# A change to a kernel

A Trainium2 kernel in raw Bass. Each change is traced through the code before it is run; then its result is given, and at the end why.

## The inputs

From the reference program:

~~~python
kernel_name = 'mk_xattn_seq_d1_seqx_r2_015b94'
~~~

The reference program's inputs, by name, type and shape:

~~~text
x: float32 [2, 2048, 640]
ctx_2048: float32 [2, 77, 1024]
L0_xattn_Wq: float32 [640, 640]
L0_xattn_Wk: float32 [640, 1024]
L0_xattn_Wv: float32 [640, 1024]
L0_xattn_Wk_ip: float32 [640, 1024]
L0_xattn_Wv_ip: float32 [640, 1024]
L0_xattn_Wo: float32 [640, 640]
L0_xattn_bo: float32 [640]
~~~

## The kernel

This version passes the check below. Parts that the changes do not touch are left out, as marked.

~~~python
import numpy as np
from contextlib import ExitStack
import concourse.bass as bass
from concourse import mybir
F32 = mybir.dt.float32
F32R = mybir.dt.float32r
F16 = mybir.dt.float16
ALU = mybir.AluOpType
ACT = mybir.ActivationFunctionType
AX_X = mybir.AxisListType.X
HEADS = 20
P = 128
TB = 512
def xattn_kernel(nc, x, ctx, wq, wk, wv, wo, bo, out):
    NB, _, G, _ = x.shape
    C = G * P
    HG = HEADS // G
    D = C // HEADS
    CC = ctx.shape[1]
    BL = ctx.shape[2]
    B = 2
    L = BL // B
    BPB = NB // B
    NU = NB * G
    TT = TB // P
    SCALE = float(D) ** -0.5
    TINY = 1e-30
    UP = 2.0 ** 15
    WARM_UP = 8
    RS = 3
    ROW_STEP = P // D
    def exists(t):
        return not isinstance(t, int) or 0 <= t < NB
    def shift(t, g, n):
        return t + (g + n) // G, (g + n) % G
    def nth(t, g):
        return t * G + g
    def slot_uses(t, g):
        return t * len(range(g % RS, G, RS)) + g // RS + 1
    def slot_before(t, g):
        back = next(n for n in range(1, 2 * G) if (g - n) % G % RS == g % RS)
        return shift(t, g, -back)
    def out_tiles(t, g):
        if isinstance(t, int):
            if (t, g) == (NB - 1, G - 2):
                return [(NB - 2, G - 3), (NB - 2, G - 2)]
            if (t, g) == (NB - 1, G - 1):
                return [(NB - 2, G - 1)]
            if t >= NB or (t, g) < (1, 1):
                return []
        return [(t - 1, g - 1) if g >= 1 else (t - 2, G - 1)]
    def filling(t, g):
        return isinstance(t, int) and t * G + g <= G
    def value_group(t, g):
        return (nth(t, g) + 1,) if isinstance(t, int) and -1 <= nth(t, g) < G - 1 else ()
    def query_group(t, g):
        return (nth(t, g) + 2,) if isinstance(t, int) and 0 <= nth(t, g) < G - 2 else ()
    def wo_chunks(t, g):
        return {0: (0, 1, 2), 1: (3, 4)}.get(g, ()) if isinstance(t, int) and t == 0 else ()
    def wo_top_at(t, g):
        return {(0, 1): (0, 1), (0, 2): (2, 3), (0, 3): (4,)}.get((t, g), ()) if isinstance(t, int) else ()
    def wo_scale_at(t, g):
        return {(0, 4): (0, 1), (1, 0): (2, 3), (1, 1): (4,)}.get((t, g), ()) if isinstance(t, int) else ()
    def is_scaling(t, g):
        return isinstance(t, int) and (t, g) == (0, G - 1)
    def term_rows(term):
        return slice(1 + term, P, ROW_STEP)
    def is_last(t):
        return isinstance(t, int) and t == NB - 1
    def has_next(t):
        return not isinstance(t, int) or 0 <= t < NB - 1
    def x_split_at(t, g):
        return t + 1 if g == 2 and has_next(t) else None
    def wo_split_at(t, g):
        return {(0, 4): (0, 1), (1, 1): (2, 3, 4)}.get((t, g), ()) if isinstance(t, int) else ()
    def attn_split_at(t, g):
        if isinstance(t, int) and (t, g) == (NB - 1, G - 1):
            return NB - 1, (0, 1, 2)
        if isinstance(t, int) and t == NB:
            return NB - 1, (3, 4) if g == 0 else ()
        return (t - 1, range(G)) if g == 0 and exists(t - 1) else (t, ())
    def run(engine, step, first, end):
        for g in (G - 2, G - 1):
            step(-1, g)
        for t in range(first):
            for g in range(G):
                step(t, g)
        with engine.Fori(first, end) as t:
            for g in range(G):
                step(t, g)
        for t in range(end, NB):
            for g in range(G):
                step(t, g)
        step(NB, 0)
    LOOP = (2, NB - 2)
    LOOP_PE = (BPB + 1, NB - 1)
    FIRST_DVE, FIRST_POOL = (0, 2), (1, 3, 4)
    LAST_DVE, LAST_POOL = (1, 3), (0, 2, 4)
    with ExitStack() as stack:
        def sb(name, shape, dt, into=stack):
            return into.enter_context(nc.sbuf_tensor(name, shape, dt))
        def sem(name):
            return stack.enter_context(nc.semaphore(name))
        def sems(name, n):
            return [sem(f"{name}{i}") for i in range(n)]
        wq_hi = sb("wq_hi", [P, G, C], F32R)
        with ExitStack() as start_up:
# ... lines 108 to 111 left out
        wo_lo = sb("wo_lo", [P, G, C], F16)
        tops = sb("tops", [P, G + 1], F32)
        sums = sb("sums", [P, G + 1], F32)
        ups = sb("ups", [P, G + 1], F32)
        v_rel = sb("v_rel", [P, G], F32)
        out_scale = sb("out_scale", [P, G], F32)
        all_ones = sb("all_ones", [P, P], F32)
        k_packed = sb("k_packed", [P, HG, G, BL], F32R)
        head_mask = sb("head_mask", [P, HG], F32)
        k_diag = sb("k_diag", [P, G, B, HG * L], F32R)
        v_hi = sb("v_hi", [L, B, C], F16)
        v_lo = sb("v_lo", [L, B, C], F16)
# ... lines 124 to 132 left out
        q_lo = sb("q_lo", [P, RS, TB], F32R)
        q_packed = sb("q_packed", [P, RS, HG, TB], F32R)
        mx = sb("mx", [P, RS, HG, TT], F32)
        mxT = sb("mxT", [HG * TT, RS, P], F32R)
        with ExitStack() as start_up:
            wk_sb = sb("wk_sb", [P, CC, C], F32, start_up)
            k_hi = sb("k_hi", [P, G, BL], F32R, start_up)
            k_lo = sb("k_lo", [P, G, BL], F32R, start_up)
        p_f = sb("p_f", [L, HG, TB], F32)
        p_hi = sb("p_hi", [L, HG, TB], F16)
        p_lo = sb("p_lo", [L, HG, TB], F16)
        rden_t = sb("rden_t", [P, TB // D], F32)
        rden = sb("rden", [P, TB], F32)
        attn = sb("attn", [P, G, TB], F32)
        with ExitStack() as start_up:
            wv_sb = sb("wv_sb", [P, G, CC * P], F32, start_up)
            ctx_sb = sb("ctx_sb", [P, CC, BL], F32, start_up)
            vT = sb("vT", [P, BL], F32, start_up)
        attn_hi = sb("attn_hi", [P, G, TB], F16)
        attn_lo = sb("attn_lo", [P, G, TB], F16)
        x_res = sb("x_res", [P, RS, TB], F32)
        out_sb = sb("out_sb", [P, RS, TB], F32)
        def bank(name):
            return stack.enter_context(nc.psum_tensor(name, [P, 512], F32))
        ps_q, ps_o, ps_pv, ps_den = bank("ps_q"), bank("ps_o"), bank("ps_pv"), bank("ps_den")
        ps_s = [bank("ps_s0"), bank("ps_s1")]
        ps_m = [bank("ps_m0"), bank("ps_m1")]
        ps_mT = ps_m[0][0:HG * TT, 512 - P:512]
        ps_k = [ps_s[0], ps_s[1], ps_pv, ps_den, ps_o]
        ps_v, ps_vt = ps_o[:, 0:BL], ps_o[0:L, 512 - B * P:512]
        ps_sum = ps_o[:, 0:G + 1]
        ps_last = [ps_q, ps_m[0], ps_m[1], ps_o, ps_s[0]]
        def out_bank(t, k):
            if is_last(t):
                return ps_last[k]
            return ps_q if isinstance(t, int) and (t, k) == (NB - 2, G - 2) else ps_o
        bias_in, ctx_in = sem("bias_in"), sems("ctx_in", CC // 2)
        wq_in, wo_in, x_in = sems("wq_in", G), sems("wo_in", G), sems("x_in", G)
        wk_in, wv_in = sems("wk_in", CC), sems("wv_in", G)
        kpack_in, q_cleared = sem("kpack_in"), sem("q_cleared")
        wq_hi_done, wq_lo_done = sem("wq_hi_done"), sem("wq_lo_done")
        wo_hi_done, wo_lo_done, wo_scaled = sem("wo_hi_done"), sem("wo_lo_done"), sem("wo_scaled")
        ones_done, tops_done, summed, scale_done = sem("ones_done"), sem("tops_done"), sem("summed"), sem("scale_done")
        rescaled, res_done, last_biased = sem("rescaled"), sem("res_done"), sem("last_biased")
        warm_ready = sem("warm_ready")
        zero_done, ident_done, mask_done, const_done = sem("zero_done"), sem("ident_done"), sem("mask_done"), sem("const_done")
        kproj_done, khi_done, klo_done, diag_done = sem("kproj_done"), sem("khi_done"), sem("klo_done"), sem("diag_done")
        vproj_done, vscale_done, vT_done = sem("vproj_done"), sem("vscale_done"), sem("vT_done")
        vtr_done, vhi_done, vlo_done = sem("vtr_done"), sem("vhi_done"), sem("vlo_done")
        xhi_done, xlo_dve, xlo_pool = sem("xhi_done"), sem("xlo_dve"), sem("xlo_pool")
        q_chunks, qhi_done, qlo_done = sem("q_chunks"), sem("qhi_done"), sem("qlo_done")
        pack_in = sems("pack_in", RS)
        PACK = 16 * (3 + 1)
        ms_done, max_done, mT_done, mT_copied = sem("ms_done"), sem("max_done"), sem("mT_done"), sem("mT_copied")
        s_done, pf_done, phi_done = sem("s_done"), sem("pf_done"), sem("phi_done")
        plo_done = sem("plo_done")
        pv_done, den_done, inv_done = sem("pv_done"), sem("den_done"), sem("inv_done")
        rden_done, norm_done = sem("rden_done"), sem("norm_done")
        ahi_done, alo_dve, alo_pool = sem("ahi_done"), sem("alo_dve"), sem("alo_pool")
        o_chunks, outs_done = sem("o_chunks"), sem("outs_done")
        res_in, out_in = sems("res_in", RS), sems("out_in", RS)
        last_done, last_in = sem("last_done"), sem("last_in")
        block = stack.enter_context(nc.Block())
        @block.sync
        def _(sp):
            def load_x(t, chunks):
                for c in chunks:
                    if exists(t - 1):
                        sp.wait_ge(q_chunks, G * nth(t - 1, 0) + c + 1)
                    sp.dma_start(x_f[:, c, :], x[t, :, c, :]).then_inc(x_in[c], 16)
# ... lines 203 to 206 left out
            def load_w(g):
                sp.dma_start(wq_sb[:, g, :], wq[:, g, :]).then_inc(wq_in[g], 16)
                if g == 0:
                    load_x(0, range(G))
                    sp.dma_start(bias[:, :], bo).then_inc(bias_in, 16)
                sp.dma_start(wv_sb[:, g, :], wv[:, g, :]).then_inc(wv_in[g], 16)
# ... lines 213 to 222 left out
            def load_max(t, g):
                sp.wait_ge(mT_copied, nth(t, g) + 1)
                sp.dma_start(q_packed[0:1, g % RS, :, :].bitcast(F32).rearrange("o i (a c) -> o (i a) c", c=P),
                             mxT[:, g % RS, :].bitcast(F32)).then_inc(pack_in[g % RS], 16)
            def pack_q(t, g):
                for terms, src, done in (((2, 0), q_hi, qhi_done), ((1,), q_lo, qlo_done)):
                    sp.wait_ge(done, nth(t, g) + 1)
                    for term in terms:
                        sp.dma_start(q_packed[term_rows(term), g % RS, :, :].bitcast(F32),
                                     src[:, g % RS, :].bitcast(F32)).then_inc(pack_in[g % RS], 16)
            def step(t, g):
                if exists(shift(t, g, 1)[0]):
                    load_max(*shift(t, g, 1))
                if isinstance(t, int) and nth(t, g) in (-1, 0):
                    load_w(nth(t, g) + G - 1)
                xt = t + 2 if g == G - 1 else t + 1
                if exists(xt) and not (isinstance(xt, int) and xt == 0):
                    load_x(xt, {G - 1: (0, 1), 0: (2, 3), 1: (4,)}.get(g, ()))
                for c in wo_chunks(t, g):
                    sp.dma_start(wo_sb[:, c, :], wo[:, c, :]).then_inc(wo_in[c], 16)
                if exists(shift(t, g, 2)[0]):
                    pack_q(*shift(t, g, 2))
            run(sp, step, *LOOP)
        @block.gpsimd
        def _(pool):
# ... lines 248 to 256 left out
            nc.gpsimd.memset(ones[:, :], 1.0).then_inc(const_done, 1)
            nc.gpsimd.memset(all_ones[:, :], 1.0).then_inc(ones_done, 1)
            def x_low(t, chunks):
                for c in chunks:
                    pool.wait_ge(xhi_done, G * t + c + 1)
                    nc.gpsimd.tensor_tensor(x_lo[:, c, :], x_f[:, c, :], x_hi[:, c, :].bitcast(F32),
                                            ALU.subtract).then_inc(xlo_pool, 1)
            def p_low(t, g, i):
                pool.wait_ge(phi_done, HG * nth(t, g) + i + 1)
                pool.wait_ge(pf_done, HG * nth(t, g) + i + 1)
                if exists(shift(t, g, -1)[0]):
                    pool.wait_ge(pv_done, nth(t, g))
                nc.gpsimd.tensor_tensor(p_lo[:, i, :], p_f[:, i, :], p_hi[:, i, :],
                                        ALU.subtract).then_inc(plo_done, 1)
            def attn_low(t, chunks):
                for c in chunks:
                    pool.wait_ge(ahi_done, G * t + c + 1)
                    nc.gpsimd.tensor_tensor(attn_lo[:, c, :], attn[:, c, :], attn_hi[:, c, :],
                                            ALU.subtract).then_inc(alo_pool, 1)
            x_low(0, FIRST_POOL)
            def wq_low(c):
                pool.wait_ge(wq_hi_done, c + 1)
                pool.wait_ge(wq_lo_done, c)
                nc.gpsimd.tensor_tensor(wq_lo[:, c, :], wq_sb[:, c, :], wq_hi[:, c, :].bitcast(F32),
                                        ALU.subtract).then_inc(wq_lo_done, 1)
            wq_low(1)
            def wo_low(c):
                pool.wait_ge(wo_hi_done, c + 1)
                nc.gpsimd.tensor_tensor(wo_lo[:, c, :], wo_sb[:, c, :], wo_hi[:, c, :],
                                        ALU.subtract).then_inc(wo_lo_done, 1)
# ... lines 287 to 305 left out
        def _(act):
            def x_high(t, chunks):
                for c in chunks:
                    act.wait_ge(x_in[c], 16 * (t + 1))
                    if exists(t - 1):
                        act.wait_ge(q_chunks, G * nth(t - 1, G - 1) + c + 1)
                    nc.scalar.copy(x_hi[:, c, :], x_f[:, c, :]).then_inc(xhi_done, 1)
            def start_k():
                for g in range(G):
                    act.wait_ge(kproj_done, g + 1)
                    nc.scalar.copy(k_hi[:, g, :], ps_k[g][:, 0:BL]).then_inc(khi_done, 1)
            def diagonal_k(b, heads):
                act.wait_ge(mask_done, 1)
                act.wait_ge(khi_done, G)
                for i in heads:
                    nc.scalar.mul(k_diag[:, :, b, L * i:L * (i + 1)],
                                  k_hi[:, :, L * b:L * (b + 1)].bitcast(F32),
                                  head_mask[:, i:i + 1]).then_inc(diag_done, 1)
            def w_high(w_in, w_sb, w_hi, done, chunks):
                for c in chunks:
                    act.wait_ge(w_in[c], 16)
                    nc.scalar.copy(w_hi[:, c, :], w_sb[:, c, :]).then_inc(done, 1)
            def wo_high(groups):
                for k in groups:
                    act.wait_ge(wo_scaled, k + 1)
                    nc.scalar.copy(wo_hi[:, k, :], wo_sb[:, k, :]).then_inc(wo_hi_done, 1)
            def v_high(g):
                act.wait_ge(vtr_done, B * (g + 1))
                nc.scalar.copy(v_hi[:, :, P * g:P * (g + 1)],
                               ps_vt.rearrange("l (b c) -> l b c", b=B)).then_inc(vhi_done, 1)
            def q_high(t, g):
                act.wait_ge(q_chunks, G * (nth(t, g) + 1))
                if exists(slot_before(t, g)[0]):
                    act.wait_ge(s_done, HG * (nth(*slot_before(t, g)) + 1))
                nc.scalar.copy(q_hi[:, g % RS, :], ps_q[:, :]).then_inc(qhi_done, 1)
            def attn_high(t, chunks):
                for c in chunks:
                    act.wait_ge(norm_done, G * t + c + 1)
                    if isinstance(t, int) and t == 0 and c < G - 1:
                        act.wait_ge(rescaled, c + 1)
                    if exists(t - 1):
                        act.wait_ge(o_chunks, G * nth(t - 1, G - 1) + c + 1)
                    nc.scalar.copy(attn_hi[:, c, :], attn[:, c, :]).then_inc(ahi_done, 1)
            def exponentials(t, g, i):
                act.wait_ge(s_done, HG * nth(t, g) + i + 1)
                if exists(shift(t, g, -1)[0]):
                    act.wait_ge(plo_done, HG * (nth(t, g) - 1) + i + 1)
                nc.scalar.activation(p_f[:, i, :], ps_s[i % 2][0:L, :], ACT.Exp,
                                     scale=SCALE).then_inc(pf_done, 1)
                if exists(shift(t, g, -1)[0]):
                    act.wait_ge(pv_done, nth(t, g))
                nc.scalar.activation(p_hi[:, i, :], ps_s[i % 2][0:L, :], ACT.Exp,
                                     scale=SCALE).then_inc(phi_done, 1)
            def copy_max(t, g):
                act.wait_ge(mT_done, nth(t, g) + 1)
                if exists(slot_before(t, g)[0]):
                    act.wait_ge(s_done, HG * (nth(*slot_before(t, g)) + 1))
                nc.scalar.copy(mxT[:, g % RS, :], ps_mT).then_inc(mT_copied, 1)
            def load_residual(t, k):
                if is_last(t):
                    return
                if exists(slot_before(t, k)[0]):
                    act.wait_ge(outs_done, nth(*slot_before(t, k)) + 1)
                act.dma_start(x_res[:, k % RS, :], x[t, :, k, :]).then_inc(res_in[k % RS], 16)
            def add_bias(t, k):
                act.wait_ge(res_in[k % RS], 16 * slot_uses(t, k))
                nc.scalar.add(x_res[:, k % RS, :], x_res[:, k % RS, :], bias[:, k:k + 1]).then_inc(res_done, 1)
            def add_last_bias(k):
                act.wait_ge(xlo_pool, G * NB - len(FIRST_DVE))
                nc.scalar.add(x_f[:, k, :], x_f[:, k, :], bias[:, k:k + 1]).then_inc(last_biased, 1)
            def store(t, k):
                act.wait_ge(outs_done, nth(t, k) + 1)
                if is_last(t):
                    act.dma_start(out[t, k], x_f[:, k, :]).then_inc(last_in, 16)
                    return
                act.dma_start(out[t, k], out_sb[:, k % RS, :]).then_inc(out_in[k % RS], 16)
            w_high(wq_in, wq_sb, wq_hi, wq_hi_done, (0,))
            x_high(0, range(G))
            start_k()
            diagonal_k(0, range(HG))
            act.wait_ge(bias_in, 16)
            w_high(wq_in, wq_sb, wq_hi, wq_hi_done, (1,))
            def step(t, g):
# ... lines 389 to 399 left out
                attn_high(at, [c for c in (0, 1) if c in chunks])
                if exists(t):
                    exponentials(t, g, 2)
                for v in value_group(t, g) if exists(t) else ():
                    v_high(v)
                if exists(shift(t, g, 1)[0]):
                    copy_max(*shift(t, g, 1))
                for v in value_group(t, g) if not exists(t) else ():
                    v_high(v)
                if exists(t):
                    exponentials(t, g, 3)
                attn_high(at, [c for c in (2, 3) if c in chunks])
                for tile in out_tiles(*shift(t, g, 1)):
                    load_residual(*tile)
                attn_high(at, [c for c in (4,) if c in chunks])
                if xt is not None:
                    x_high(xt, range(0, 4))
                if exists(shift(t, g, 2)[0]):
                    q_high(*shift(t, g, 2))
                if xt is not None:
                    x_high(xt, (4,))
                w_high(wq_in, wq_sb, wq_hi, wq_hi_done, query_group(*shift(t, g, 1)))
                if isinstance(t, int) and t == 0 and g <= 1:
                    diagonal_k(1, range(HG // 2 * g, HG // 2 * (g + 1)))
                wo_high(wo_split_at(t, g))
            run(act, step, *LOOP)
            for k in range(G):
                store(NB - 1, k)
            for i in range(RS):
                act.wait_ge(out_in[i], 16 * (NB - 1) * len(range(i, G, RS)))
            act.wait_ge(last_in, 16 * G)
        @block.vector
        def _(dve):
            def start_k():
                for g in range(G):
                    dve.wait_ge(khi_done, g + 1)
                    nc.vector.tensor_tensor(k_lo[:, g, :], ps_k[g][:, 0:BL], k_hi[:, g, :].bitcast(F32),
                                            ALU.subtract).then_inc(klo_done, 1)
            def wq_low(chunks):
                for c in chunks:
                    dve.wait_ge(wq_hi_done, c + 1)
                    nc.vector.tensor_tensor(wq_lo[:, c, :], wq_sb[:, c, :],
                                            wq_hi[:, c, :].bitcast(F32), ALU.subtract).then_inc(wq_lo_done, 1)
            def scale_v(g):
                dve.wait_ge(vproj_done, g + 1)
                nc.vector.tensor_reduce(v_scale[:, g:g + 1], ps_v, AX_X, ALU.max,
                                        apply_absolute_value=True).then_inc(vscale_done, 1)
                dve.wait_ge(vscale_done, 3 * g + 1)
                nc.vector.tensor_scalar(v_scale[:, g:g + 1], v_scale[:, g:g + 1], TINY, None,
                                        ALU.max).then_inc(vscale_done, 1)
                dve.wait_ge(vscale_done, 3 * g + 2)
                nc.vector.reciprocal(v_inv[:, g:g + 1], v_scale[:, g:g + 1]).then_inc(vscale_done, 1)
                dve.wait_ge(vscale_done, 3 * g + 3)
                nc.vector.tensor_scalar(vT[:, :], ps_v, v_inv[:, g:g + 1], None, ALU.mult).then_inc(vT_done, 1)
            def wo_largest(groups):
                for k in groups:
                    dve.wait_ge(wo_in[k], 16)
                    nc.vector.tensor_reduce(tops[:, k:k + 1], wo_sb[:, k, :], AX_X, ALU.max,
                                            apply_absolute_value=True).then_inc(tops_done, 1)
            def v_largest():
                dve.wait_ge(vscale_done, 3 * G)
                nc.vector.tensor_reduce(tops[:, G:G + 1], v_scale[:, :], AX_X, ALU.max).then_inc(tops_done, 1)
            def find_scales():
                dve.wait_ge(summed, 1)
                nc.vector.tensor_scalar(sums[:, :], ps_sum, TINY, None, ALU.max).then_inc(scale_done, 1)
                dve.wait_ge(scale_done, 1)
                nc.vector.reciprocal(ups[:, :], sums[:, :]).then_inc(scale_done, 1)
                nc.vector.tensor_scalar(out_scale[:, :], sums[:, 0:G], sums[:, G:G + 1], 1.0 / (UP * UP),
                                        ALU.mult, ALU.mult).then_inc(scale_done, 1)
                dve.wait_ge(scale_done, 3)
                nc.vector.tensor_scalar(v_rel[:, :], v_scale[:, :], ups[:, G:G + 1], UP,
                                        ALU.mult, ALU.mult).then_inc(scale_done, 1)
                dve.wait_ge(scale_done, 4)
            def wo_scale(groups):
                for k in groups:
                    nc.vector.tensor_scalar(wo_sb[:, k, :], wo_sb[:, k, :], ups[:, k:k + 1], UP,
                                            ALU.mult, ALU.mult).then_inc(wo_scaled, 1)
            def rescale(g):
                dve.wait_ge(norm_done, g + 1)
                nc.vector.tensor_scalar(attn[:, g, :], attn[:, g, :], v_rel[:, g:g + 1], None,
                                        ALU.mult).then_inc(rescaled, 1)
            def v_low(g):
                dve.wait_ge(vhi_done, g + 1)
                nc.vector.tensor_tensor(v_lo[:, :, P * g:P * (g + 1)], ps_vt.rearrange("l (b c) -> l b c", b=B),
                                        v_hi[:, :, P * g:P * (g + 1)], ALU.subtract).then_inc(vlo_done, 1)
            def x_low(t, chunks):
                for c in chunks:
                    dve.wait_ge(xhi_done, G * t + c + 1)
                    nc.vector.tensor_tensor(x_lo[:, c, :], x_f[:, c, :], x_hi[:, c, :].bitcast(F32),
                                            ALU.subtract).then_inc(xlo_dve, 1)
            def q_low(t, g):
                dve.wait_ge(qhi_done, nth(t, g) + 1)
                nc.vector.tensor_tensor(q_lo[:, g % RS, :], ps_q[:, :], q_hi[:, g % RS, :].bitcast(F32),
                                        ALU.subtract).then_inc(qlo_done, 1)
            def reduce_max(t, g, tt):
                dve.wait_ge(ms_done, TT * nth(t, g) + tt + 1)
                if exists(slot_before(t, g)[0]):
                    dve.wait_ge(mT_done, nth(*slot_before(t, g)) + 1)
                nc.vector.tensor_reduce(mx[:, g % RS, :, tt],
                                        ps_m[tt % 2][:, 0:HG * L].rearrange("p (h k) -> p h k", k=L),
                                        AX_X, ALU.max).then_inc(max_done, 1)
            def invert_den(t, g):
                dve.wait_ge(pv_done, nth(t, g) + 1)
                nc.vector.transpose(rden[:, :], ps_den[:, :]).then_inc(den_done, 1)
                dve.wait_ge(den_done, nth(t, g) + 1)
                nc.vector.reciprocal(rden_t[:, :], rden[:, 0:TB:D]).then_inc(inv_done, 1)
                dve.wait_ge(inv_done, nth(t, g) + 1)
                nc.vector.transpose(rden[:, :], rden_t[:, :].unsqueeze(2).to_broadcast([P, TB // D, D])
                                    ).then_inc(rden_done, 1)
            def normalise(t, g):
                dve.wait_ge(rden_done, nth(t, g) + 1)
                if exists(t - 1):
                    dve.wait_ge(alo_pool, G * (t - 1) + g + 1)
                if isinstance(t, int) and t == 0 and g < G - 1:
                    nc.vector.tensor_tensor(attn[:, g, :], ps_pv[:, :], rden[:, :], ALU.mult).then_inc(norm_done, 1)
                    return
                nc.vector.scalar_tensor_tensor(attn[:, g, :], ps_pv[:, :], v_rel[:, g:g + 1], rden[:, :],
                                               ALU.mult, ALU.mult).then_inc(norm_done, 1)
            def attn_low(t, c):
                dve.wait_ge(ahi_done, G * t + c + 1)
                nc.vector.tensor_tensor(attn_lo[:, c, :], attn[:, c, :], attn_hi[:, c, :],
                                        ALU.subtract).then_inc(alo_dve, 1)
            def finish_out(t, k):
                if is_last(t):
                    dve.wait_ge(last_done, k + 1)
                    dve.wait_ge(last_biased, k + 1)
                    nc.vector.scalar_tensor_tensor(x_f[:, k, :], out_bank(t, k)[:, :], out_scale[:, k:k + 1],
                                                   x_f[:, k, :], ALU.mult, ALU.add).then_inc(outs_done, 1)
                    return
                dve.wait_ge(o_chunks, G * (nth(t, k) + 1))
                dve.wait_ge(res_done, nth(t, k) + 1)
                if exists(slot_before(t, k)[0]):
                    dve.wait_ge(out_in[k % RS], 16 * slot_uses(*slot_before(t, k)))
                nc.vector.scalar_tensor_tensor(out_sb[:, k % RS, :], out_bank(t, k)[:, :], out_scale[:, k:k + 1],
                                               x_res[:, k % RS, :], ALU.mult, ALU.add).then_inc(outs_done, 1)
            nc.vector.memset(v_hi[:, 0, 0:TB], 1.0).then_inc(warm_ready, 1)
            dve.wait_ge(ident_done, 1)
            nc.vector.tensor_reduce(head_mask[:, :], ident[:, :].rearrange("p (d i) -> p i d", i=HG),
                                    AX_X, ALU.max).then_inc(mask_done, 1)
            wq_low((0,))
            x_low(0, FIRST_DVE)
            start_k()
            def step(t, g):
                at, chunks = attn_split_at(t, g)
                last_t, last_g = shift(t, g, -1)
                if is_last(at) and 3 in chunks:
                    attn_low(at, 3)
                if exists(shift(t, g, 1)[0]):
                    reduce_max(*shift(t, g, 1), 0)
                    reduce_max(*shift(t, g, 1), 1)
                for v in value_group(t, g) if exists(t) else ():
                    scale_v(v)
                if exists(shift(t, g, 1)[0]):
                    reduce_max(*shift(t, g, 1), 2)
                    reduce_max(*shift(t, g, 1), 3)
                for v in value_group(t, g) if not exists(t) else ():
                    scale_v(v)
                for v in value_group(t, g):
                    v_low(v)
                if is_scaling(*shift(t, g, 1)):
                    v_largest()
                if exists(last_t):
                    invert_den(last_t, last_g)
                    normalise(last_t, last_g)
                if is_scaling(t, g):
                    find_scales()
                wo_scale(wo_scale_at(t, g))
                for tile in out_tiles(t, g):
                    finish_out(*tile)
                if is_last(at) and 1 in chunks:
                    attn_low(at, 1)
                if exists(shift(t, g, 2)[0]):
                    q_low(*shift(t, g, 2))
                wo_largest(wo_top_at(t, g))
                if is_scaling(t, g):
                    for k in range(G - 1):
                        rescale(k)
            run(dve, step, *LOOP)
            for k in range(G):
                finish_out(NB - 1, k)
        @block.tensor
        def _(pe):
            def warm_up():
                pe.wait_ge(warm_ready, 1)
                for _ in range(WARM_UP):
                    nc.tensor.matmul(ps_q[:, :], v_hi[:, 0, 0:P], v_hi[:, 0, 0:TB], start=True, stop=True)
            def start_k():
                for c in range(CC):
                    pe.wait_ge(ctx_in[c // 2], 16)
                    pe.wait_ge(wk_in[c], 16)
                    for g in range(G):
                        last = nc.tensor.matmul(ps_k[g][:, 0:BL], wk_sb[:, c, P * g:P * (g + 1)], ctx_sb[:, c, :],
                                                start=(c == 0), stop=(c == CC - 1))
                        if c == CC - 1:
                            last.then_inc(kproj_done, 1)
            def project_v(g, chunks):
                if g == 0:
                    pe.wait_ge(klo_done, G)
                else:
                    pe.wait_ge(vlo_done, g)
                pe.wait_ge(wv_in[g], 16)
                for c in chunks:
                    last = nc.tensor.matmul(ps_v, wv_sb[:, g, P * c:P * (c + 1)], ctx_sb[:, c, :],
                                            start=(c == 0), stop=(c == CC - 1))
                if CC - 1 in chunks:
                    last.then_inc(vproj_done, 1)
            def sum_tops():
                pe.wait_ge(ones_done, 1)
                pe.wait_ge(tops_done, G + 1)
                pe.wait_ge(vlo_done, G)
                nc.tensor.matmul(ps_sum, all_ones[:, :], tops[:, :], start=True, stop=True).then_inc(summed, 1)
            def transpose_v(g):
                pe.wait_ge(ident_done, 1)
                pe.wait_ge(vT_done, g + 1)
                for b in range(B):
                    nc.tensor.transpose(ps_vt[:, P * b:P * (b + 1)], vT[:, L * b:L * (b + 1)],
                                        ident[:, :]).then_inc(vtr_done, 1)
            def project(ps, w_hi, w_lo, a_hi, a_lo, k, chunks, ready, done):
                for c in chunks:
                    ready(c)
                    for n, (w, a) in enumerate(((w_hi, a_hi), (w_lo, a_hi), (w_hi, a_lo))):
                        last = nc.tensor.matmul(ps[:, :], w[:, k, P * c:P * (c + 1)], a[:, c, :],
                                                start=(c == 0 and n == 0), stop=(c == G - 1 and n == 2))
                    last.then_inc(done, 1)
            def wait_x(t, c):
                pe.wait_ge(xhi_done, G * t + c + 1)
                if isinstance(t, int) and t == 0 and c in FIRST_DVE:
                    pe.wait_ge(xlo_dve, FIRST_DVE.index(c) + 1)
                elif isinstance(t, int) and t == 0:
                    pe.wait_ge(xlo_pool, FIRST_POOL.index(c) + 1)
                else:
                    pe.wait_ge(xlo_pool, G * t + c + 1 - len(FIRST_DVE))
            def wait_attn(t, c):
                pe.wait_ge(ahi_done, G * t + c + 1)
                if is_last(t) and c in LAST_DVE:
                    pe.wait_ge(alo_dve, LAST_DVE.index(c) + 1)
                elif is_last(t):
                    pe.wait_ge(alo_pool, G * t + LAST_POOL.index(c) + 1)
                else:
                    pe.wait_ge(alo_pool, G * t + c + 1)
            def project_q(t, g, chunks):
                def ready(c):
                    if isinstance(t, int) and t == 0 and c == 0:
                        pe.wait_ge(wq_hi_done, g + 1)
                        pe.wait_ge(wq_lo_done, g + 1)
                    if g == 0:
                        wait_x(t, c)
                if 0 in chunks and exists(shift(t, g, -1)[0]):
                    pe.wait_ge(qlo_done, nth(t, g))
                project(ps_q, wq_hi, wq_lo, x_hi, x_lo, g, chunks, ready, q_chunks)
            def max_scores(t, g, tt, b):
                if tt == 0:
                    pe.wait_ge(qhi_done, nth(t, g) + 1)
                if tt >= 2:
                    pe.wait_ge(max_done, TT * nth(t, g) + tt - 1)
                elif exists(shift(t, g, -1)[0]):
                    pe.wait_ge(max_done, TT * (nth(t, g) - 1) + tt + 3)
                    pe.wait_ge(mT_copied, nth(t, g))
                nc.tensor.matmul(ps_m[tt % 2][:, 0:HG * L], q_hi[:, g % RS, P * tt:P * (tt + 1)],
                                 k_diag[:, g, b, :], start=True, stop=True).then_inc(ms_done, 1)
            def transpose_max(t, g):
                pe.wait_ge(max_done, TT * (nth(t, g) + 1))
                nc.tensor.transpose(ps_mT, mx[:, g % RS, :, :].rearrange("p i t -> p (i t)"),
                                    ident[:, :]).then_inc(mT_done, 1)
            def scores(t, g, i, b):
                if i == 0:
                    pe.wait_ge(pack_in[g % RS], PACK * slot_uses(t, g))
                if i >= 2 or exists(shift(t, g, -1)[0]):
                    pe.wait_ge(phi_done, HG * nth(t, g) + i - 1)
                nc.tensor.matmul(ps_s[i % 2][0:L, :], k_packed[:, i, g, L * b:L * (b + 1)],
                                 q_packed[:, g % RS, i, :], start=True, stop=True).then_inc(s_done, 1)
            def values(t, g, b):
                def attend(v, p, **flags):
                    for i in range(HG):
                        nc.tensor.matmul(ps_pv[D * i:D * (i + 1), :], v[:, b, P * g + D * i:P * g + D * (i + 1)],
                                         p[:, i, :], tile_position=(0, D * i), **flags)
                def add_up(p, **flags):
                    for i in range(HG):
                        last = nc.tensor.matmul(ps_den[D * i:D * (i + 1), :], ones[:, :], p[:, i, :],
                                                tile_position=(0, D * i), **flags)
                    return last
                pe.wait_ge(phi_done, HG * (nth(t, g) + 1))
                if exists(shift(t, g, -1)[0]):
                    pe.wait_ge(norm_done, nth(t, g))
                attend(v_hi, p_hi, start=True, stop=False)
                attend(v_lo, p_hi, start=False, stop=False)
                add_up(p_hi, start=True, stop=False)
                pe.wait_ge(plo_done, HG * (nth(t, g) + 1))
                attend(v_hi, p_lo, start=False, stop=True)
                add_up(p_lo, start=False, stop=True).then_inc(pv_done, 1)
            def project_out(t, k, chunks):
                def ready(c):
                    if isinstance(t, int) and t == 0 and c == 0:
                        pe.wait_ge(wo_hi_done, k + 1)
                        pe.wait_ge(wo_lo_done, k + 1)
                    if k == 0:
                        wait_attn(t, c)
                if chunks[0] == 0 and out_bank(t, k) is ps_q:
                    pe.wait_ge(qlo_done, NU)
                elif chunks[0] == 0 and exists(shift(t, k, -1)[0]):
                    pe.wait_ge(outs_done, nth(t, k))
                elif chunks[0] == 0:
                    pe.wait_ge(scale_done, 1)
                project(out_bank(t, k), wo_hi, wo_lo, attn_hi, attn_lo, k, chunks, ready, o_chunks)
            def last_tiles(c):
                wait_attn(NB - 1, c)
                for k in range(G):
                    if c == 0 and k == 0:
                        pe.wait_ge(outs_done, nth(NB - 2, G - 1))
                    if c == 0 and k == 1:
                        pe.wait_ge(max_done, TT * NU)
                        pe.wait_ge(mT_copied, NU)
                    if c == 0 and k == 3:
                        pe.wait_ge(outs_done, nth(NB - 1, 0))
                    if c == 0 and k == 4:
                        pe.wait_ge(phi_done, HG * NU)
                    for n, (w, a) in enumerate(((wo_hi, attn_hi), (wo_lo, attn_hi), (wo_hi, attn_lo))):
                        last = nc.tensor.matmul(ps_last[k][:, :], w[:, k, P * c:P * (c + 1)], a[:, c, :],
                                                start=(c == 0 and n == 0), stop=(c == G - 1 and n == 2))
                    if c == G - 1:
                        last.then_inc(last_done, 1)
            warm_up()
            start_k()
            def batch(t):
                return t // BPB if isinstance(t, int) else B - 1
            def fill(t, g):
                max_t, max_g = shift(t, g, 1)
                last_t, last_g = shift(t, g, -1)
                query = shift(t, g, 2)
# ... lines 729 to 731 left out
                if (t, g) == (-1, G - 1):
                    project_v(0, range(0, CC // 2))
                    pe.wait_ge(diag_done, HG)
                    max_scores(max_t, max_g, 0, batch(max_t))
                    max_scores(max_t, max_g, 1, batch(max_t))
                    project_v(0, range(CC // 2, CC))
                    max_scores(max_t, max_g, 2, batch(max_t))
                    max_scores(max_t, max_g, 3, batch(max_t))
                    project_q(*query, (0,))
                    transpose_max(max_t, max_g)
                    project_q(*query, (1,))
                    transpose_v(0)
# ... lines 744 to 747 left out
                if value_group(t, g):
                    max_scores(max_t, max_g, 0, batch(max_t))
                    max_scores(max_t, max_g, 1, batch(max_t))
                if (t, g) == (0, 0):
                    pe.wait_ge(kpack_in, 16 * 3)
                    pe.wait_ge(const_done, 2)
                if exists(t):
                    scores(t, g, 0, batch(t))
                    scores(t, g, 1, batch(t))
                if exists(last_t):
                    pe.wait_ge(vlo_done, nth(t, g))
                    values(last_t, last_g, batch(last_t))
                if not value_group(t, g):
                    max_scores(max_t, max_g, 0, batch(max_t))
                    max_scores(max_t, max_g, 1, batch(max_t))
                project_q(*query, (0,))
                max_scores(max_t, max_g, 2, batch(max_t))
                max_scores(max_t, max_g, 3, batch(max_t))
                scores(t, g, 2, batch(t))
                if is_scaling(t, g):
                    sum_tops()
                for v in value_group(t, g):
                    transpose_v(v)
                if not exists(last_t):
                    project_q(*query, (1,))
                scores(t, g, 3, batch(t))
                if exists(last_t):
                    project_q(*query, (1,))
                transpose_max(max_t, max_g)
                project_q(*query, range(2, G))
            def step(t, g):
                max_t, max_g = shift(t, g, 1)
                last_t, last_g = shift(t, g, -1)
                tiles = out_tiles(t, g)
                if filling(t, g):
                    fill(t, g)
                    return
                if isinstance(t, int) and (t, g) == (1, 1):
                    pe.wait_ge(diag_done, HG * B)
                values(last_t, last_g, batch(last_t))
                if exists(t):
                    scores(t, g, 0, batch(t))
                    scores(t, g, 1, batch(t))
                if exists(max_t):
                    max_scores(max_t, max_g, 0, batch(max_t))
                    max_scores(max_t, max_g, 1, batch(max_t))
                if tiles:
                    project_out(*tiles[0], (0, 1))
                if exists(max_t):
                    max_scores(max_t, max_g, 2, batch(max_t))
                    max_scores(max_t, max_g, 3, batch(max_t))
                if exists(t):
                    scores(t, g, 2, batch(t))
                if tiles:
                    project_out(*tiles[0], (2, 3))
                if exists(t):
                    scores(t, g, 3, batch(t))
                if exists(max_t):
                    transpose_max(max_t, max_g)
                if tiles:
                    project_out(*tiles[0], (4,))
                if exists(shift(t, g, 2)[0]):
                    project_q(*shift(t, g, 2), range(G))
                for tile in tiles[1:]:
                    project_out(*tile, range(G))
                if isinstance(t, int) and (t, g) == (NB - 1, G - 1):
                    last_tiles(0)
                if isinstance(t, int) and t == NB:
# ... lines 816 to 818 left out
def kernel(x, ctx_2048, L0_xattn_Wq, L0_xattn_Wk, L0_xattn_Wv, L0_xattn_Wk_ip, L0_xattn_Wv_ip, L0_xattn_Wo,
# ... lines 820 to 822 left out
    Bn, S, C = x.shape
    _, L, CC = ctx_2048.shape
    G = C // P
    NB = Bn * S // TB
    def w_layout(w):
        w = np.asarray(w)
        return np.ascontiguousarray(w.reshape(w.shape[0], -1, P).transpose(2, 1, 0))
    def heads_inside(w):
        w = np.asarray(w)
        return w.reshape(G, P * HEADS // C, C // HEADS, -1).transpose(0, 2, 1, 3).reshape(w.shape)
    def by_group(w):
        w = w_layout(w)
        return np.ascontiguousarray(w.reshape(P, -1, G, P).transpose(0, 2, 1, 3).reshape(P, G, -1))
# ... lines 836 to 845 left out
    aps = [nc.dram_tensor(f"in_{n}", a.shape, mybir.dt.from_np(a.dtype), kind="ExternalInput").ap()
           for n, a in arrays.items()]
    out = nc.dram_tensor("out", (NB, G, P, TB), F32, kind="ExternalOutput").ap()
# ... lines 849 to 853 left out
~~~

## The check

Each version is built for the chip and then run in the instruction-level simulator with its race detector on. The run must end, and the outputs must be finite and agree with the reference within bounds. A version can fail by a data race, a semaphore race, a deadlock, NaN or inf, wrong values, a read of memory that it has not written, or a refusal by the build. The simulator fills memory that was never written with NaN and refuses most reads of bytes that still belong to an earlier tile.

## Change 1, to the kernel above

~~~diff
--- before.py
+++ after.py
@@ -58,9 +58,9 @@
     def wo_chunks(t, g):
         return {0: (0, 1, 2), 1: (3, 4)}.get(g, ()) if isinstance(t, int) and t == 0 else ()
     def wo_top_at(t, g):
-        return {(0, 1): (0, 1), (0, 2): (2, 3), (0, 3): (4,)}.get((t, g), ()) if isinstance(t, int) else ()
+        return {(0, 0): (0,), (0, 1): (1, 2), (0, 2): (3, 4)}.get((t, g), ()) if isinstance(t, int) else ()
     def wo_scale_at(t, g):
-        return {(0, 4): (0, 1), (1, 0): (2, 3), (1, 1): (4,)}.get((t, g), ()) if isinstance(t, int) else ()
+        return {(0, 3): (0, 1), (1, 0): (2, 3), (1, 1): (4,)}.get((t, g), ()) if isinstance(t, int) else ()
     def is_scaling(t, g):
         return isinstance(t, int) and (t, g) == (0, G - 1)
     def term_rows(term):
@@ -72,7 +72,7 @@
     def x_split_at(t, g):
         return t + 1 if g == 2 and has_next(t) else None
     def wo_split_at(t, g):
-        return {(0, 4): (0, 1), (1, 1): (2, 3, 4)}.get((t, g), ()) if isinstance(t, int) else ()
+        return {(0, 4): (0,), (1, 1): (1, 2, 3), (1, 3): (4,)}.get((t, g), ()) if isinstance(t, int) else ()
     def attn_split_at(t, g):
         if isinstance(t, int) and (t, g) == (NB - 1, G - 1):
             return NB - 1, (0, 1, 2)
@@ -160,7 +160,7 @@
         ps_mT = ps_m[0][0:HG * TT, 512 - P:512]
         ps_k = [ps_s[0], ps_s[1], ps_pv, ps_den, ps_o]
         ps_v, ps_vt = ps_o[:, 0:BL], ps_o[0:L, 512 - B * P:512]
-        ps_sum = ps_o[:, 0:G + 1]
+        ps_wsum, ps_vsum = ps_m[0][:, HG * L:HG * L + G], ps_o[:, 0:1]
         ps_last = [ps_q, ps_m[0], ps_m[1], ps_o, ps_s[0]]
         def out_bank(t, k):
             if is_last(t):
@@ -172,7 +172,8 @@
         kpack_in, q_cleared = sem("kpack_in"), sem("q_cleared")
         wq_hi_done, wq_lo_done = sem("wq_hi_done"), sem("wq_lo_done")
         wo_hi_done, wo_lo_done, wo_scaled = sem("wo_hi_done"), sem("wo_lo_done"), sem("wo_scaled")
-        ones_done, tops_done, summed, scale_done = sem("ones_done"), sem("tops_done"), sem("summed"), sem("scale_done")
+        ones_done, tops_done, scale_done = sem("ones_done"), sem("tops_done"), sem("scale_done")
+        wo_summed, v_summed = sem("wo_summed"), sem("v_summed")
         rescaled, res_done, last_biased = sem("rescaled"), sem("res_done"), sem("last_biased")
         warm_ready = sem("warm_ready")
         zero_done, ident_done, mask_done, const_done = sem("zero_done"), sem("ident_done"), sem("mask_done"), sem("const_done")
@@ -412,6 +413,7 @@
                 for tile in out_tiles(*shift(t, g, 1)):
                     load_residual(*tile)
                 attn_high(at, [c for c in (4,) if c in chunks])
+                wo_high(wo_split_at(t, g))
                 if xt is not None:
                     x_high(xt, range(0, 4))
                 if exists(shift(t, g, 2)[0]):
@@ -421,7 +423,6 @@
                 w_high(wq_in, wq_sb, wq_hi, wq_hi_done, query_group(*shift(t, g, 1)))
                 if isinstance(t, int) and t == 0 and g <= 1:
                     diagonal_k(1, range(HG // 2 * g, HG // 2 * (g + 1)))
-                wo_high(wo_split_at(t, g))
             run(act, step, *LOOP)
             for k in range(G):
                 store(NB - 1, k)
@@ -459,18 +460,25 @@
             def v_largest():
                 dve.wait_ge(vscale_done, 3 * G)
                 nc.vector.tensor_reduce(tops[:, G:G + 1], v_scale[:, :], AX_X, ALU.max).then_inc(tops_done, 1)
-            def find_scales():
-                dve.wait_ge(summed, 1)
-                nc.vector.tensor_scalar(sums[:, :], ps_sum, TINY, None, ALU.max).then_inc(scale_done, 1)
+            def find_wo_scales():
+                dve.wait_ge(wo_summed, 1)
+                nc.vector.tensor_scalar(sums[:, 0:G], ps_wsum, TINY, None, ALU.max).then_inc(scale_done, 1)
                 dve.wait_ge(scale_done, 1)
-                nc.vector.reciprocal(ups[:, :], sums[:, :]).then_inc(scale_done, 1)
+                nc.vector.reciprocal(ups[:, 0:G], sums[:, 0:G]).then_inc(scale_done, 1)
+            def find_v_scale():
+                dve.wait_ge(v_summed, 1)
+                nc.vector.tensor_scalar(sums[:, G:G + 1], ps_vsum, TINY, None, ALU.max).then_inc(scale_done, 1)
+                dve.wait_ge(scale_done, 3)
+                nc.vector.reciprocal(ups[:, G:G + 1], sums[:, G:G + 1]).then_inc(scale_done, 1)
                 nc.vector.tensor_scalar(out_scale[:, :], sums[:, 0:G], sums[:, G:G + 1], 1.0 / (UP * UP),
                                         ALU.mult, ALU.mult).then_inc(scale_done, 1)
-                dve.wait_ge(scale_done, 3)
+                dve.wait_ge(scale_done, 4)
                 nc.vector.tensor_scalar(v_rel[:, :], v_scale[:, :], ups[:, G:G + 1], UP,
                                         ALU.mult, ALU.mult).then_inc(scale_done, 1)
-                dve.wait_ge(scale_done, 4)
+                dve.wait_ge(scale_done, 6)
             def wo_scale(groups):
+                if groups:
+                    dve.wait_ge(scale_done, 2)
                 for k in groups:
                     nc.vector.tensor_scalar(wo_sb[:, k, :], wo_sb[:, k, :], ups[:, k:k + 1], UP,
                                             ALU.mult, ALU.mult).then_inc(wo_scaled, 1)
@@ -551,6 +559,9 @@
                     scale_v(v)
                 if exists(shift(t, g, 1)[0]):
                     reduce_max(*shift(t, g, 1), 2)
+                if is_scaling(*shift(t, g, 1)):
+                    find_wo_scales()
+                if exists(shift(t, g, 1)[0]):
                     reduce_max(*shift(t, g, 1), 3)
                 for v in value_group(t, g) if not exists(t) else ():
                     scale_v(v)
@@ -562,8 +573,10 @@
                     invert_den(last_t, last_g)
                     normalise(last_t, last_g)
                 if is_scaling(t, g):
-                    find_scales()
-                wo_scale(wo_scale_at(t, g))
+                    find_v_scale()
+                if is_scaling(*shift(t, g, -1)):
+                    rescale(2)
+                    rescale(3)
                 for tile in out_tiles(t, g):
                     finish_out(*tile)
                 if is_last(at) and 1 in chunks:
@@ -572,8 +585,9 @@
                     q_low(*shift(t, g, 2))
                 wo_largest(wo_top_at(t, g))
                 if is_scaling(t, g):
-                    for k in range(G - 1):
-                        rescale(k)
+                    rescale(0)
+                    rescale(1)
+                wo_scale(wo_scale_at(t, g))
             run(dve, step, *LOOP)
             for k in range(G):
                 finish_out(NB - 1, k)
@@ -603,11 +617,16 @@
                                             start=(c == 0), stop=(c == CC - 1))
                 if CC - 1 in chunks:
                     last.then_inc(vproj_done, 1)
-            def sum_tops():
+            def sum_wo(t, g):
+                pe.wait_ge(max_done, TT * nth(t, g) + 1)
                 pe.wait_ge(ones_done, 1)
+                pe.wait_ge(tops_done, G)
+                nc.tensor.matmul(ps_wsum, all_ones[:, :], tops[:, 0:G], start=True, stop=True).then_inc(wo_summed, 1)
+            def sum_v():
                 pe.wait_ge(tops_done, G + 1)
                 pe.wait_ge(vlo_done, G)
-                nc.tensor.matmul(ps_sum, all_ones[:, :], tops[:, :], start=True, stop=True).then_inc(summed, 1)
+                nc.tensor.matmul(ps_vsum, all_ones[:, :], tops[:, G:G + 1], start=True,
+                                 stop=True).then_inc(v_summed, 1)
             def transpose_v(g):
                 pe.wait_ge(ident_done, 1)
                 pe.wait_ge(vT_done, g + 1)
@@ -699,7 +718,7 @@
                 elif chunks[0] == 0 and exists(shift(t, k, -1)[0]):
                     pe.wait_ge(outs_done, nth(t, k))
                 elif chunks[0] == 0:
-                    pe.wait_ge(scale_done, 1)
+                    pe.wait_ge(scale_done, 3)
                 project(out_bank(t, k), wo_hi, wo_lo, attn_hi, attn_lo, k, chunks, ready, o_chunks)
             def last_tiles(c):
                 wait_attn(NB - 1, c)
@@ -761,11 +780,13 @@
                     max_scores(max_t, max_g, 0, batch(max_t))
                     max_scores(max_t, max_g, 1, batch(max_t))
                 project_q(*query, (0,))
+                if is_scaling(*shift(t, g, 1)):
+                    sum_wo(max_t, max_g)
                 max_scores(max_t, max_g, 2, batch(max_t))
                 max_scores(max_t, max_g, 3, batch(max_t))
                 scores(t, g, 2, batch(t))
                 if is_scaling(t, g):
-                    sum_tops()
+                    sum_v()
                 for v in value_group(t, g):
                     transpose_v(v)
                 if not exists(last_t):
~~~

### Trace

1. Hunks in order.
 - `wo_top_at`, `wo_scale_at`, `wo_split_at`: the step tables for reducing, scaling and splitting `wo_sb`.
 - `ps_sum` in `ps_o` becomes `ps_wsum` (in `ps_m[0]`, columns HG*L to HG*L+5) and `ps_vsum` (`ps_o` column 0).
 - `summed` becomes `wo_summed` and `v_summed`.
 - ACT: `wo_high` moves up, ahead of `x_high` and `q_high`.
 - DVE: `find_scales` splits into `find_wo_scales` and `find_v_scale`; `scale_done` now ends at 6; `wo_scale` gains a wait.
 - DVE step: `find_wo_scales` sits between `reduce_max` 2 and 3; the rescales split over two steps; `wo_scale` moves to the end.
 - PE: `sum_tops` becomes `sum_wo` and `sum_v`; `project_out` waits for `scale_done` 3; `sum_wo` is placed before `max_scores` 2.

2. Constants: G=5, HG=4, D=32, TT=4. `is_scaling` holds at (0,4). `is_scaling(*shift(t, g, 1))` holds at (0,3), and the -1 form at (1,0). Symbolic trips start at t=2 (LOOP) and `is_scaling` rejects non-integers, so nothing new falls inside Fori.

3. Can the earlier `wo_largest` starve? DVE (0,0) waits for `wo_in[0]`, which SP issues in its step (0,0) after `load_max(0,1)` and `load_x`. `load_max(0,1)` needs `mT_copied` 2, hence PE `transpose_max(0,1)` and DVE `reduce_max(0,1)`, which stands at the front of DVE (0,0). The `load_x` waits are for `q_chunks` of (0,0). SP's `pack_q(0,2)` comes after the wo loads and needs `q_low(0,2)`, which precedes `wo_largest` on DVE. Chunks 1,2 at (0,1) are also loaded at SP (0,0); chunks 3,4 at (0,2) are loaded at SP (0,1), whose printed waits concern earlier work. No cycle shows.

4. `tops_done` reaches 1, 3, 5 at the ends of DVE (0,0), (0,1), (0,2). `v_largest` makes it 6 at (0,3). `sum_wo` waits for 5 and reads `tops[:, 0:G]`; `v_largest` writes column G only, which is disjoint. `sum_v` waits for 6. The new waits match the producers.

5. PSUM placement: could `sum_wo` damage or collide in `ps_m[0]`? At PE (0,3), `max_t,max_g` is (0,4). `value_group(0,3)` is (4,), so `max_scores` 0 and 1 go first, and tile 0 waits `mT_copied` 4, so ACT's read of the previous `ps_mT` is over. `sum_wo` waits `max_done` 4*4+1=17: `reduce_max(0,4,0)` has finished with the bank. The concurrent `reduce_max` 1 reads `ps_m[1]`. The write is therefore alone.

6. Does the next matmul destroy the sums? `max_scores` 2 writes columns 0:HG*L with `start=True`. The Trainium skill's PSUM page says `first_mm` clears written bits for the bank's written quadrants but not data, so `ps_wsum` stays readable, and no matmul accumulates onto it. The columns are disjoint.

7. Does DVE read `ps_wsum` while PE writes that bank? `find_wo_scales` follows `reduce_max` 2, which waited `ms_done` 4*4+3=19, so `max_scores` 2 is complete. `max_scores` 3 goes to `ps_m[1]`, and `scores` 2 and 3 to `ps_s`. The next PE write in `ps_m[0]` is `transpose_max(0,4)`, waiting `max_done` 20, incremented by `reduce_max` 3. DVE issues that only after `dve.wait_ge(scale_done, 1)`, which completes the PSUM read. This closes the bank conflict, even if the sum columns came near `ps_mT`.

8. Is there a loop between PE and DVE here? PE needs `max_done` 17 from the first reduction of DVE (0,3); DVE needs `wo_summed` after `reduce_max` 2. `scale_v(4)` lies between and needs `vproj_done` 5. The project lines for later value groups are left out (partly left out: fill), but the diff does not touch them; the only new PE waits are for earlier DVE work. After `sum_wo`, PE issues tiles 2 and 3 without needing `find_wo_scales`. Progress holds.

9. `scale_done` by hand: sums[0:G] gives 1, waited; ups[0:G] gives 2. `sums[:, G:G+1]` gives 3, waited; reciprocal 4; `out_scale` 5; wait 4; `v_rel` 6; wait 6. Can the increment of `out_scale` satisfy the wait for 4 before the reciprocal finishes? The reciprocal is ahead on the same strict FIFO DVE queue, and `scale_done` has only DVE increments, so 4 means the reciprocal. `out_scale` reads both halves of `sums`, already waited for. `wo_scale` waits 2, covering its `ups[:, k]`.

10. `ps_vsum`: `sum_v` at PE (0,4) waits `vlo_done` 5, after every `ps_v` and `ps_vt` read. `ones_done` was already waited on PE by `sum_wo`. DVE reads column 0 after `v_summed`. The first `project_out(0,0)`, at PE (1,1), now waits `scale_done` 3, the increment of exactly that read; the old value 1 would have been met too early, and the change moved it. Operands are F32, with 5 and 1 output columns in one bank, written over 128 partitions before being read.

11. Rescale: 0 and 1 run at DVE (0,4) after `v_rel` is waited. 2 and 3 run at (1,0), after `normalise(0,4)`. The order 0,1,2,3 agrees with ACT's `rescaled` c+1. Is ACT (1,0) stuck on rescale 2? DVE reaches it after `invert_den(0,4)`, which needs `values(0,4)` on PE, which comes before PE's `max_scores(1,1)`. ACT's exponentials 2, `copy_max` and exponentials 3 precede chunks 2,3 and do not need the rescale, so DVE gets there. `normalise(1,0)` overwrites `attn` only after `alo_pool` 1.

12. Weight chain: `wo_scaled` reaches 2 at DVE (0,3), 4 at (1,0), 5 at (1,1). ACT asks for 1 at (0,4); 2,3,4 at (1,1); 5 at (1,3). `wo_high` now precedes `q_high` in the step: at ACT (1,1) it needs DVE (1,0), whose `q_low(1,2)` needs `q_high(1,2)` from ACT (1,0), already issued. Moving `wo_scale` after `q_low` is therefore harmless; the same holds at (0,4), against DVE (0,3).

13. Consumers: `project_out(0,k)` for k=0..3 runs at PE (1,1), (1,2), (1,3), (1,4), and k=4 at (2,0). They need `wo_hi_done` 1..5, supplied by ACT (0,4), (1,1), (1,1), (1,1), (1,3). Each comes in time. Pool's calls of `wo_low` are left out (partly left out: kernel); `wo_low` itself waits `wo_hi_done` c+1 and increments in order.

14. Memory reuse: the start-up allocations near `wo_lo` are left out, so an overlay cannot be read off. For the weights, `wo_high(0)` at ACT (0,4) follows ACT `q_high(0,4)`, whose `q_chunks` count required `wq_lo_done` 5, so the reads of `wq_sb` precede it. No buffer is added and only one semaphore is net new.

15. Forecast: a pass. The riskiest access is DVE's read of `ps_wsum` in a bank shared with the max scores; it is closed by `reduce_max` 2's `ms_done` wait before it and by `transpose_max` waiting `max_done` 20 after it. The remaining doubt is the left-out Pool schedule and allocation lines.

Verdict before the run: it passes the check (chance of passing: 86 in 100).

### Result

The version passed the check.

## Why change 1 passed

A near version failed with a data race:

~~~text
PsumBankConflict: PSUM bank conflict (core 0): DVE READ(ps_m0) and the earlier PE WRITE(ps_m0) both use PSUM bank 6, partitions 0-31, and nothing orders them: the earlier instruction is PE instruction #272 and engine DVE is only synchronized with PE instructions through #271.
Prior Instruction I-3472 :  PE Matmult wait:S[tops_done]>=5 out=[dt.float32@ps_m0_set+308:[[512, 128], [1, 5]]] in=[dt.float32@tops_set:[[6, 128], [1, 5]], dt.float32@all_ones_set:[[128, 128], [1, 128]]] start_tensor_calc=True stop_tensor_calc=True tile_size=(128, 128) tile_position=(0, 0)  update:S[wo_summed]++1
[cut]
~~~

From that version to this one:

~~~diff
--- before.py
+++ after.py
@@ -618,5 +618,6 @@
                 if CC - 1 in chunks:
                     last.then_inc(vproj_done, 1)
-            def sum_wo():
+            def sum_wo(t, g):
+                pe.wait_ge(max_done, TT * nth(t, g) + 1)
                 pe.wait_ge(ones_done, 1)
                 pe.wait_ge(tops_done, G)
@@ -780,7 +781,7 @@
                     max_scores(max_t, max_g, 1, batch(max_t))
                 project_q(*query, (0,))
+                if is_scaling(*shift(t, g, 1)):
+                    sum_wo(max_t, max_g)
                 max_scores(max_t, max_g, 2, batch(max_t))
-                if is_scaling(*shift(t, g, 1)):
-                    sum_wo()
                 max_scores(max_t, max_g, 3, batch(max_t))
                 scores(t, g, 2, batch(t))
~~~

The tightest place is `ps_wsum`, five columns of the bank that also holds the max scores. The Trainium skill's PSUM page decides it: two engines on one bank and quadrant collide even at disjoint columns.

Two lines keep it right. `pe.wait_ge(max_done, TT * nth(t, g) + 1)` waits for 17, so `reduce_max(0,4,0)` has left `ps_m[0]`. And `sum_wo(max_t, max_g)` now precedes `max_scores` 2. That matmul's increment takes `ms_done` to 19, and the skill says matmuls complete in program order, so DVE's wait for 19 also covers the sum.

The near version called `sum_wo()` after `max_scores` 2. Its message names PE #272, which writes at `ps_m0_set+308` and increments `wo_summed`, with DVE synchronized only through #271. Likely #271 is `max_scores` 2 and the reader is `reduce_max` 2; the part of the message shown names no DVE instruction. The read covers columns 0 to 307 and the sum 308 to 312, yet the bank is one.

Afterwards, `transpose_max` waits for `max_done` 20, which DVE reaches only past `find_wo_scales` and its wait for `scale_done` 1.

On a chip. No chip run of this version is shown, and a pass in the simulator leaves that open.

The trace in hindsight. Steps 5 and 7 decided it: `max_done` 17 before the sum and `ms_done` 19 before DVE's read. Neither states the link that the near run exposes, that the sum precedes `max_scores` 2 and so completes under its count; step 7 uses it only implicitly.

Step 3 is loose: "`reduce_max(0,1)`, which stands at the front of DVE (0,0)". Only parts 0 and 1 do; 2 and 3 follow `scale_v(1)`, and `mT_copied` 2 needs all four. They still precede `wo_largest`.

The other counts hold on recount: `tops_done` 1, 3, 5; `scale_done` up to 6; `wo_scaled` 2, 4, 5.

Steps 8, 13 and 14 rested partly on left-out lines. The pass settles their doubts for the simulator: no deadlock and no overlay fault appeared.

To carry over. When a matmul result is put into spare columns of a PSUM bank that another engine reads, order the write against every read of that bank in the quadrants it writes, before and after, since disjoint columns do not help. Check which matmul's increment the next reader waits for, and that the new matmul comes before it.
